# A change to a kernel

A Trainium2 kernel in raw Bass. Each change is traced through the code before it is run; then its result is given, and at the end why.

## The inputs

From the reference program:

~~~python
kernel_name = 'mk_adaln_attn_ffn_d1_seqx_r8_7fe160'
~~~

The reference program's inputs, by name, type and shape:

~~~text
x: float32 [128, 32, 512]
itok_B_0_15: int32 [128]
itok_B_8_3872: int32 [128]
L0_cond_weights: float32 [16, 32, 32]
L0_attn_Wq_c: float32 [192, 512]
L0_attn_bq_c: float32 [192]
L0_attn_Wq_up: float32 [6144, 192]
L0_attn_bq_up: float32 [6144]
L0_attn_Wkv_c: float32 [128, 512]
L0_attn_bkv_c: float32 [128]
L0_attn_Wkv_up: float32 [8192, 64]
L0_attn_bkv_up: float32 [8192]
L0_attn_Wo: float32 [512, 128]
L0_attn_bo: float32 [512]
L0_cond2_log_dt: float32 [32]
L0_cond2_C: float32 [32, 64, 2]
L0_cond2_log_A_real: float32 [32, 64]
L0_cond2_A_imag: float32 [32, 64]
L0_cond2_D: float32 [32]
L0_ffn_qweight: int32 [512, 384]
L0_ffn_weight_scale: float32 [512, 1]
L0_ffn_weight_zero_point: float32 [512, 1]
L0_ffn_bias: float32 [512]
~~~

## The kernel

This version passes the check below. Parts that the changes do not touch are left out, as marked.

~~~python
from contextlib import ExitStack
import math
import concourse.bass as bass
from concourse import mybir
F32 = mybir.dt.float32
F32R = mybir.dt.float32r
I32 = mybir.dt.int32
ALU = mybir.AluOpType
ACT = mybir.ActivationFunctionType
AX = mybir.AxisListType
P = 128
B, C, T = 128, 32, 512
NH = 32
QL, KVL, NOPE, ROPE, VH = 192, 64, 128, 64, 128
QH = NOPE + ROPE
# ... lines 16 to 28 stand in the diff
LN2_LO = math.log(2.0) - LN2_HI
INV_2PI = 1.0 / (2.0 * math.pi)
PI_HI = 6.28125
PI_MID = math.floor((2 * math.pi - PI_HI) * 2.0 ** 20) / 2.0 ** 20
PI_LO = 2 * math.pi - PI_HI - PI_MID
PI_IN = 3.1415925
LA, LC = 16, 32
# ... lines 36 to 40 left out
    def sb(self, name, shape, dt=F32):
        return self.ctx.enter_context(self.nc.sbuf_tensor(name, shape, dt))
# ... lines 43 to 46 left out
def f(ap):
    return ap.bitcast(F32)
def attention_weights(nc, d, w, ps, scratch):
# ... lines 50 to 68 left out
    const_ready = m.sem("const_ready")
    wcT_ready, wcT_high, wcT_done = (m.sem(n) for n in ("wcT_ready", "wcT_high", "wcT_done"))
    fold_ready, fold_high, fold_done = (m.sem(n) for n in ("fold_ready", "fold_high", "fold_done"))
    wvT_ready, wvT_high, wvT_done = (m.sem(n) for n in ("wvT_ready", "wvT_high", "wvT_done"))
# ... lines 73 to 76 left out
    with nc.Block() as block:
        @block.sync
        def _(sp):
            wq_c, wkv_c = d["L0_attn_Wq_c"], d["L0_attn_Wkv_c"]
            sp.dma_start(wc_raw[:, 0, :], wq_c[0:P, :]).then_inc(wc_in, 16)
            sp.dma_start(wc_raw[0:64, 1, :], wq_c[P:QL, :]).then_inc(wc_in, 16)
            sp.dma_start(wc_raw[64:P, 1, :], wq_c[P:QL, :]).then_inc(wc_in, 16)
            sp.dma_start(wc_raw[:, 2, :], wkv_c).then_inc(wc_in, 16)
            wkv = d["L0_attn_Wkv_up"].rearrange("(h n) c -> n h c", h=NH)
            sp.dma_start(wk[:], wkv[0:NOPE]).then_inc(wk_in, 16)
            wq = d["L0_attn_Wq_up"].rearrange("(h n) c -> n h c", h=NH)
            for n in range(2):
                hs = slice(n * NH // 2, (n + 1) * NH // 2)
                sp.dma_start(wq_nope[:, hs, :], wq[0:NOPE, hs]).then_inc((wq_in0, wq_in1)[n], 16)
                sp.dma_start(wq_rope[:, hs, :], wq[NOPE:QH, hs]).then_inc((wq_in0, wq_in1)[n], 16)
            sp.dma_start(wv[:], wkv[NOPE:NOPE + VH]).then_inc(wv_in, 16)
        @block.gpsimd
        def _(pool):
# ... lines 95 to 102 stand in the diff
            pool.affine_select(out=w["ident"][:], in_=w["ident"][:], compare_op=ALU.not_equal, fill=1.0,
                               base=0, pattern=[[-1, P]], channel_multiplier=1).then_inc(ident_ready, 1)
            pool.wait_ge(mix_copied, 2)
            pool.dma_start(scratch["mix"], mixed[:]).then_inc(mix_stored, 16)
            pool.wait_ge(mix_stored, 16)
        @block.tensor
        def _(pe):
            pe.wait_ge(ident_ready, 2)
            pe.wait_ge(wc_in, 64)
            for m_ in range(3):
                for t in range(TT):
                    mm = pe.transpose(ps[:, m_, t * P:(t + 1) * P], wc_raw[:, m_, t * P:(t + 1) * P],
                                      w["ident"][:])
                mm.then_inc(wcT_ready, 1)
# ... lines 117 to 122 left out
            for g in range(QUADS):
# ... lines 124 to 130 left out
                for j in range(4):
                    h = 4 * g + j
                    lat, rope = slice(j * P, j * P + 64), slice(j * P + 64, (j + 1) * P)
                    pe.matmul(ps[:, a, lat], wq_nope[:, h, 0:P], wk[:, h, :], start=True, stop=True)
                    pe.matmul(ps[:, a, rope], wq_rope[:, h, 0:P], w["ident"][0:64, 0:64], start=True, stop=True)
                    for half in (0, 64):
                        out = ps[half:half + 64, b, :]
                        pe.matmul(out[:, lat], wq_nope[:, h, P:QL], wk[:, h, :], start=True, stop=True)
                        mm = pe.matmul(out[:, rope], wq_rope[:, h, P:QL], w["ident"][0:64, 0:64],
                                       start=True, stop=True)
                mm.then_inc(fold_ready, 1)
            pe.wait_ge(wv_in, 16)
            pe.wait_ge(wcT_done, 3)
            pe.wait_ge(const_ready, 1)
            for p in range(NPAIR):
                mm = pe.transpose(ps[:, p // 4, (p % 4) * P:(p % 4 + 1) * P],
                                  wv[:, 2 * p:2 * p + 2, :].rearrange("v h c -> v (h c)"), w["ident"][:])
                if p % 4 == 3:
                    mm.then_inc(wvT_ready, 1)
            pe.wait_ge(bias_in, 16 * 6)
            pe.wait_ge(fold_done, 2 * QUADS)
            pe.transpose(ps[:, 7, 0:NH], bq_raw[:, 0:NOPE], w["ident"][0:NH, 0:NH]).then_inc(bq_turned, 1)
# ... lines 153 to 159 left out
        def _(act):
# ... lines 161 to 163 left out
            act.dma_start(bq_raw[:], d["L0_attn_bq_up"].rearrange("(h n) -> h n", h=NH)).then_inc(bias_in, 16)
            act.dma_start(bkv_raw[:], d["L0_attn_bkv_up"].rearrange("(h n) -> h n", h=NH)).then_inc(bias_in, 16)
            act.dma_start(w["bq_c"][:, 0:1], col(d["L0_attn_bq_c"][0:P])).then_inc(bias_in, 16)
            act.dma_start(w["bq_c"][0:64, 1:2], col(d["L0_attn_bq_c"][P:QL])).then_inc(bias_in, 16)
            act.dma_start(w["bq_c"][64:P, 1:2], col(d["L0_attn_bq_c"][P:QL])).then_inc(bias_in, 16)
            act.dma_start(w["bkv_c"][:], col(d["L0_attn_bkv_c"])).then_inc(bias_in, 16)
            for m_ in range(3):
                act.wait_ge(wcT_ready, m_ + 1)
                act.copy(w["wcT_high"][:, :, m_, :], ps[:, m_, :].rearrange("p (t n) -> p t n", t=TT)).then_inc(wcT_high, 1)
            for g in range(QUADS):
                a, b = 4 + 2 * (g % 2), 5 + 2 * (g % 2)
                act.wait_ge(fold_ready, g + 1)
                act.copy(w["m0_high"][:, g, :], ps[:, a, :]).then_inc(fold_high, 1)
                act.copy(w["m1"][:, g, :], ps[:, b, :]).then_inc(fold_high, 1)
            for n in range(4):
                act.wait_ge(wvT_ready, n + 1)
                act.copy(w["wvT_high"][:, 4 * n:4 * n + 4, :].rearrange("p a n -> p (a n)"), ps[:, n, :]).then_inc(wvT_high, 1)
# ... lines 181 to 187 stand in the diff
            for m_ in range(3):
                dve.wait_ge(wcT_high, m_ + 1)
                dve.tensor_tensor(w["wcT_low"][:, :, m_, :], ps[:, m_, :].rearrange("p (t n) -> p t n", t=TT),
                                  f(w["wcT_high"][:, :, m_, :]), ALU.subtract).then_inc(wcT_done, 1)
            for n in range(2):
                dve.wait_ge(mix_ready, n + 1)
                dve.tensor_copy(mixed[:, n * T:(n + 1) * T], ps[:, 3 + n, :]).then_inc(mix_copied, 1)
            for g in range(QUADS):
                a, b = 4 + 2 * (g % 2), 5 + 2 * (g % 2)
                dve.wait_ge(fold_high, 2 * g + 2)
                dve.tensor_tensor(w["m0_low"][:, g, :], ps[:, a, :], f(w["m0_high"][:, g, :]),
                                  ALU.subtract).then_inc(fold_done, 1)
                dve.tensor_tensor(w["m1"][64:P, g, :], ps[64:P, b, :], f(w["m1"][64:P, g, :]),
                                  ALU.subtract).then_inc(fold_done, 1)
            for n in range(4):
                dve.wait_ge(wvT_high, n + 1)
                dve.tensor_tensor(w["wvT_low"][:, 4 * n:4 * n + 4, :].rearrange("p a n -> p (a n)"), ps[:, n, :],
                                  f(w["wvT_high"][:, 4 * n:4 * n + 4, :].rearrange("p a n -> p (a n)")),
                                  ALU.subtract).then_inc(wvT_done, 1)
            dve.wait_ge(bq_turned, 1)
            dve.tensor_copy(bq_nope[:], ps[:, 7, 0:NH]).then_inc(bq_copied, 1)
            dve.wait_ge(bias_ready, 1)
            dve.tensor_copy(w["m_bias"][:], ps[:, 7, 64:64 + NH]).then_inc(bias_done, 1)
            dve.tensor_copy(w["bv_sum"][:], ps[:, 7, 100:101]).then_inc(bias_done, 1)
            dve.wait_ge(bias_done, 2)
            dve.wait_ge(wvT_done, 4)
            dve.wait_ge(fold_done, 2 * QUADS)
    m.free()
# ... lines 216 to 295 stand in the diff
                pe.matmul(out, lh, rh, start=start, stop=False)
                pe.matmul(out, lh, rl, start=False, stop=False)
                return pe.matmul(out, ll, rh, start=False, stop=stop)
# ... lines 299 to 314 stand in the diff
                        mm = three(out, w["wcT_high"][:, tt, k, :], w["wcT_low"][:, tt, k, :],
                                   h_high[:, tt, :], h_low[:, tt, :], tt == 0, tt == TT - 1)
                    if k == 1:
                        mm.then_inc(s["q_ready"], 1)
# ... lines 319 to 551 stand in the diff
    chain(dve.tensor_scalar(k, x, LOG2E, MAGIC, ALU.mult, ALU.add))
    chain(dve.tensor_scalar(k, k, MAGIC, None, ALU.subtract))
    chain(dve.scalar_tensor_tensor(out=x, in0=k, scalar=-LN2_HI, in1=x, op0=ALU.mult, op1=ALU.add))
    chain(dve.scalar_tensor_tensor(out=x, in0=k, scalar=-LN2_LO, in1=x, op0=ALU.mult, op1=ALU.add))
    chain(dve.tensor_scalar(poly, x, 1.0 / math.factorial(8), None, ALU.mult))
    for c in range(7, 0, -1):
        chain(dve.scalar_tensor_tensor(out=poly, in0=poly, scalar=1.0 / math.factorial(c), in1=x,
                                       op0=ALU.add, op1=ALU.mult))
    chain(dve.tensor_scalar(e2, k, 127.0, None, ALU.add))
    chain(dve.tensor_scalar(e2, e2, 23, None, ALU.logical_shift_left))
    two_k = e2.bitcast(F32)
    chain(dve.scalar_tensor_tensor(out=k, in0=poly, scalar=1.0, in1=two_k, op0=ALU.add, op1=ALU.mult))
    chain(dve.tensor_tensor(poly, poly, two_k, ALU.mult))
    chain(dve.scalar_tensor_tensor(out=poly, in0=two_k, scalar=-1.0, in1=poly, op0=ALU.add, op1=ALU.add))
# ... lines 566 to 572 left out
    for part in (PI_HI, PI_MID, PI_LO):
# ... lines 574 to 580 left out
def convolution_weights(nc, d, w, v, ps, scratch):
# ... lines 582 to 627 left out
    with nc.Block() as block:
        @block.sync
        def _(sp):
            sp.dma_start(log_in[:, 0:NMODE], d["L0_cond2_log_A_real"]).then_inc(s["ssm_in"], 16)
            sp.dma_start(log_in[:, NMODE:NMODE + 1], d["L0_cond2_log_dt"].rearrange("(p a) -> p a", a=1)).then_inc(s["ssm_in"], 16)
            sp.dma_start(a_imag[:], d["L0_cond2_A_imag"]).then_inc(s["ssm_in"], 16)
            sp.dma_start(c_in[:], d["L0_cond2_C"]).then_inc(s["ssm_in"], 16)
            sp.dma_start(d_row[:], d["L0_cond2_D"].rearrange("(a p) -> a p", a=1)).then_inc(s["ssm_in"], 16)
            sp.dma_start(v["bo"][:], d["L0_attn_bo"].partition_broadcast(P)).then_inc(v["bias_in"], 16)
# ... lines 637 to 654 left out
                pool.memset(tile[:, 0:LA], value).then_inc(s["const_ready"], 1)
                pool.memset(tile[:, LA:NL], 0.0).then_inc(s["const_ready"], 1)
                pool.wait_ge(s["const_ready"], 3 + 3 * n + 2)
                pool.memset(tile[0:64, 2 * LA:NL], value).then_inc(s["const_ready"], 1)
                pool.wait_ge(s["const_ready"], 3 + 3 * n + 3)
        @block.tensor
        def _(pe):
            pe.wait_ge(s["wo_in"], 16)
            for t in range(TT):
                mm = pe.transpose(ps[:, 4, t * P:(t + 1) * P], wo_raw[:, t, :], w["ident"][:])
            mm.then_inc(s["woT_ready"], 1)
            pe.wait_ge(s["wf_ready"], TT)
            for t in range(TT):
                for n in range(TT):
                    mm = pe.transpose(ps[:, t, n * P:(n + 1) * P], wf[:, n, t * P:(t + 1) * P], w["ident"][:])
                mm.then_inc(s["wfT_ready"], 1)
            pe.wait_ge(s["par_ready"], 1)
            for n in range(4):
                mm = pe.transpose(ps[:, 5, n * C:(n + 1) * C], par[:, n, :], w["ident"][0:C, 0:C])
            mm.then_inc(s["par_turned"], 1)
            pe.wait_ge(s["gf_ready"], 1)
            for h in range(C):
                mm = pe.matmul(ps[0:LA, 6 + h // 16, (h % 16) * LC:(h % 16 + 1) * LC], g_t[:, h, :],
# ... lines 678 to 791 left out
def channels(nc, d, w, v, ps, scratch, out):
    m = Memory(nc)
    R = 4
# ... lines 795 to 807 left out
    x_in = [m.sem(f"x_in{n}") for n in range(R)]
# ... lines 809 to 827 left out
    with nc.Block() as block:
# ... lines 829 to 870 left out
        def _(pe):
            def step(c, u):
# ... lines 873 to 881 left out
                if on(c - 1):
# ... lines 883 to 886 left out
                    for t in range(TT):
                        mm = pe.transpose(ps[:, 2 + q, t * P:(t + 1) * P], x1[q][:, t * P:(t + 1) * P], w["ident"][:])
                    mm.then_inc(s["b_ready"], 1)
                if on(c - 2):
# ... lines 891 to 895 left out
                    for e in range(TT):
                        mm = pe.matmul(ps[:, 4 + q, e * P:T], toep[g][:, e * P:(e + 1) * P],
                                       x1T[q][:, 0:TT - e, :].rearrange("p t b -> p (t b)"), start=(e == 0),
                                       stop=(e == TT - 1))
                    mm.then_inc(s["conv_ready"], 1)
                if on(c - 3):
# ... lines 902 to 905 left out
                    for t in range(TT):
# ... lines 907 to 909 left out
                        mm = pe.matmul(a, y_low[q][:, t, :], v["wfT_high"][:, t, :], start=False, stop=(t == TT - 1))
                    mm.then_inc(s["f_ready"], 1)
            run(pe, step)
        @block.scalar
        def _(act):
            def split(c, q):
                if past(c, 2):
                    act.wait_ge(s["a_ready"], c - 1)
                act.copy(o_high[q][:], w["o_sum"][:, bass.ds(c, 1), :].rearrange("p a b -> p (a b)")).then_inc(s["oh_done"], 1)
            def step(c, u):
# ... lines 920 to 923 left out
                if on(c - 1):
# ... lines 925 to 928 left out
                    act.copy(x1T[q][:].rearrange("p t b -> p (t b)"), ps[:, 2 + q, :]).then_inc(s["x1T_done"], 1)
                if on(c - 2):
# ... lines 931 to 934 left out
                    act.copy(y_high[q][:], y[q][:]).then_inc(s["yh_done"], 1)
            run(act, step)
        @block.vector
        def _(dve):
            def split(c, q):
                dve.wait_ge(s["oh_done"], c + 1)
                dve.tensor_tensor(o_low[q][:], w["o_sum"][:, bass.ds(c, 1), :].rearrange("p a b -> p (a b)"),
                                  f(o_high[q][:]), ALU.subtract).then_inc(s["ol_done"], 1)
            def step(c, u):
                if isinstance(c, int) and c == 0:
                    split(0, 0)
                if on(c):
# ... lines 947 to 952 left out
                    dve.tensor_tensor(backwards(x1[q]), ps[:, q, :].rearrange("b (t j) -> b t j", t=TT),
                                      x_s[u][:].rearrange("b (t j) -> b t j", t=TT), ALU.add).then_inc(s["x1_done"], 1)
# ... lines 955 to 961 left out
                if on(c + 1):
                    split(c + 1, (u + 1) % 2)
                if on(c - 3):
# ... lines 965 to 968 left out
                        dve.wait_ge(stored[q], (c - 3 - q) * 8)
                    dve.tensor_tensor(res[q][:], ps[:, 6 + q, :], x_s[g][:], ALU.add).then_inc(s["res_done"], 1)
            run(dve, step)
    m.free()
def build(nc, d, out):
# ... lines 974 to 980 stand in the diff
    w = {"ident": whole.sb("ident", [P, P]), "o_sum": whole.sb("o_sum", [VH, C, B])}
    first = Memory(nc)
    for name, shape, dt in (
            ("mix", [P, 2, P], F32), ("bq_c", [P, 2], F32), ("bkv_c", [P, 1], F32), ("m_bias", [P, NH], F32),
# ... lines 985 to 991 stand in the diff
    first.free()
    second = Memory(nc)
    v = {"bias_in": second.sem("ffn_bias_in")}
    for name, shape, dt in (
            ("bo", [P, T], F32), ("fb", [P, T], F32), ("mask", [P, TT, B], F32), ("woT_high", [VH, T], F32R),
            ("woT_low", [VH, T], F32R), ("wfT_high", [P, TT, T], F32R), ("wfT_low", [P, TT, T], F32R)):
        v[name] = second.sb(name, shape, dt)
    convolution_weights(nc, d, w, v, ps, scratch)
    channels(nc, d, w, v, ps, scratch, out)
# ... lines 1001 to 1019 left out
~~~

## The check

Each version is built for the chip and then run in the instruction-level simulator with its race detector on. The run must end, and the outputs must be finite and agree with the reference within bounds. A version can fail by a data race, a semaphore race, a deadlock, NaN or inf, wrong values, a read of memory that it has not written, or a refusal by the build. The simulator fills memory that was never written with NaN and refuses most reads of bytes that still belong to an earlier tile.

## Change 1, to the kernel above

~~~diff
--- before.py
+++ after.py
@@ -16,13 +16,17 @@
 NCOND = 16
 NMODE = 64
 TT = T // P
-CB = 8
-CT = CB * C
-NCH = B // CB
 QUADS = NH // 4
 NPAIR = NH // 2
 SCALE = 1.0 / math.sqrt(QH)
 HALF = T // 2
+SB = 16
+ST = SB * C
+HT = ST // 2
+NS = B // SB
+GH = NH // 2
+GP = GH // 2
+NU = 2 * NS
 MAGIC = 1.5 * 2.0 ** 23
 LOG2E = 1.0 / math.log(2.0)
 LN2_HI = 0.693359375
@@ -95,8 +99,7 @@
             pool.memset(w["ident"][:], 0.0).then_inc(ident_ready, 1)
             pool.memset(ones[:], 1.0).then_inc(const_ready, 1)
             pool.memset(w["mix"][:], 0.0).then_inc(const_ready, 1)
-            pool.memset(w["c_high"][:].bitcast(F32), 0.0).then_inc(const_ready, 1)
-            pool.memset(w["c_low"][:].bitcast(F32), 0.0).then_inc(const_ready, 1)
+            pool.memset(w["c"][:].bitcast(F32), 0.0).then_inc(const_ready, 1)
             pool.iota(row_id[:], pattern=[[0, 1]], base=0, channel_multiplier=1,
                       allow_small_or_imprecise_dtypes=True).then_inc(const_ready, 1)
             pool.wait_ge(ident_ready, 1)
@@ -181,7 +184,7 @@
         @block.vector
         def _(dve):
             dve.wait_ge(cond_in, 32)
-            dve.wait_ge(const_ready, 5)
+            dve.wait_ge(const_ready, 4)
             dve.tensor_copy(cond_f[:], cond_all[:]).then_inc(hot_step, 1)
             dve.wait_ge(hot_step, 1)
             dve.tensor_scalar(one_hot[:], cond_f[:], row_id[:, 0:1], None, ALU.is_equal).then_inc(hot_ready, 1)
@@ -216,80 +219,70 @@
 def attention(nc, d, w, ps, scratch):
     m = Memory(nc)
     x_in = m.sb("x_in", [P, 2, T])
-    q0_high = m.sb("q0_high", [P, CT], F32R)
-    q0_low = m.sb("q0_low", [P, CT], F32R)
-    q1_high = m.sb("q1_high", [P, CT], F32R)
-    q1_low = m.sb("q1_low", [P, CT], F32R)
-    kv = m.sb("kv", [P, CT])
-    qt = m.sb("qt", [P, NH, CT])
-    sc = m.sb("sc", [P, CB, QUADS, C])
-    pT_low = m.sb("pT_low", [P, CB, QUADS, C], F32R)
-    pT_high = m.sb("pT_high", [P, CB, QUADS, C], F32R)
-    z_high = m.sb("z_high", [P, 2, QUADS, CT], F32R)
+    h_high = m.sb("h_high", [P, TT, HT], F32R)
+    h_low = m.sb("h_low", [P, TT, HT], F32R)
+    q0_high = m.sb("q0_high", [P, ST], F32R)
+    q0_low = m.sb("q0_low", [P, ST], F32R)
+    q1_high = m.sb("q1_high", [P, ST], F32R)
+    q1_low = m.sb("q1_low", [P, ST], F32R)
+    kv = m.sb("kv", [P, ST])
+    ctok = m.sb("ctok", [P, 2, 4, KVL])
+    qt = m.sb("qt", [P, GH, ST])
+    pT_high = m.sb("pT_high", [P, 4, 2, GP, C], F32R)
+    z_high = m.sb("z_high", [P, 4, GP, P], F32R)
+    sc_at = -(-nc.sbuf_base // 32) * 32
+    sc = m.sb("sc", [P, 4, 2, GP, C])
+    assert nc.sbuf_base == sc_at + 4 * 8 * GP * C
+    pT_low = nc.alloc_sbuf_tensor_at("pT_low", [P, 4, 2, GP, C], F32R, offset=sc_at)
     z_low_at = -(-nc.sbuf_base // 32) * 32
-    z_low = m.sb("z_low", [P, 2, QUADS, CT], F32R)
-    assert nc.sbuf_base == z_low_at + 4 * 2 * QUADS * CT
-    h_high = z_low[:, 0, 0:4, :]
-    h_low = z_low[:, 0, 4:8, :]
-    ctok = z_low[:, 1, 0, :].rearrange("p (a g c) -> p a g c", a=2, g=2)
-    pT = nc.alloc_sbuf_tensor_at("pT", [P, CB, QUADS, C], F32, offset=z_low_at)
-    row_max = m.sb("row_max", [P, CB, QUADS])
-    row_sum = m.sb("row_sum", [P, CB, QUADS])
-    row_inv = m.sb("row_inv", [P, CB, QUADS])
-    names = ("x_loaded mix_loaded c_stored c_loaded h_ready h_high_done h_low_done q_ready kv_ready "
+    z_low = m.sb("z_low", [P, 4, GP, P], F32R)
+    assert nc.sbuf_base == z_low_at + 4 * 4 * GP * P
+    pT = nc.alloc_sbuf_tensor_at("pT", [P, 4, 2, GP, C], F32, offset=z_low_at + 4 * 2 * GP * P)
+    row_max = m.sb("row_max", [P, 4, 2 * GP])
+    row_sum = m.sb("row_sum", [P, 4, 2 * GP])
+    row_inv = m.sb("row_inv", [P, 4, 2 * GP])
+    names = ("x_loaded mix_loaded c_loaded h_ready h_high_done h_low_done q_ready kv_ready "
              "q_high_done q_done kv_done ct_ready ct_high_done ct_done t_ready qt_done s_ready s_taken max_done "
              "sub_done exp_done sum_done inv_done norm_done turn_done ph_done pl_done z_ready zh_done zl_done "
-             "o_ready o_done").split()
+             "out_done o_done").split()
     s = {n: m.sem(n) for n in names}
-    BT0, BS0, BZ0, BO, BX = 0, 2, 4, 6, 7
-    ZBANK = (BZ0, BZ0 + 1, BT0, BT0 + 1)
-    SP = CB // 2
+    BT, BS, BZ, BO, BX = 0, 2, 4, 6, 7
+    ZBANK = (BZ, BT, BZ, BT)
+    flat = lambda ap: ap.rearrange("p b a n -> p (b a n)")
     with nc.Block() as block:
         @block.sync
         def _(sp):
             x_v = d["x"].rearrange("(g b) c t -> (b c) g t", b=4)
             mix_v = scratch["mix"].rearrange("(g b) (c e) -> b c g e", b=4, c=C)
-            c_st = scratch["lat"].rearrange("(g p) a c -> p a g c", p=P)
             def load_x(i):
-                sp.dma_start(x_in[:], x_v[:, bass.ts(i, 2), :]).then_inc(s["x_loaded"], 16)
+                if i >= 1:
+                    sp.wait_ge(s["h_ready"], 2 * i)
+                sp.dma_start(x_in[:], x_v[:, 2 * i:2 * i + 2, :]).then_inc(s["x_loaded"], 16)
                 for b in range(4):
                     rows = slice(32 * b, 32 * b + 32)
-                    sp.dma_start(w["mix"][rows, :, rows], mix_v[b, :, bass.ts(i, 2), :]).then_inc(s["mix_loaded"], 16)
-            def store_latent(i):
-                sp.wait_ge(s["ct_done"], 1 * i + 1)
-                sp.dma_start(c_st[:, :, bass.ts(i, 2), :], f(ctok)).then_inc(s["c_stored"], 16)
-            load_x(0)
-            sp.wait_ge(s["h_ready"], 2)
-            load_x(1)
-            store_latent(0)
-            def body(i):
-                sp.wait_ge(s["h_ready"], 2 * i + 2)
-                load_x(i + 1)
-                store_latent(i)
-            with sp.Fori(1, NCH - 1) as i:
-                body(i)
-            store_latent(NCH - 1)
+                    sp.dma_start(w["mix"][rows, :, rows], mix_v[b, :, 2 * i:2 * i + 2, :]).then_inc(s["mix_loaded"], 16)
+            def load_latent(k):
+                sp.wait_ge(s["ct_done"], 2 * k + 2)
+                if k >= 1:
+                    sp.wait_ge(s["z_ready"], 8 * k)
+                for b in range(4):
+                    for half in range(2):
+                        row = 64 * (b % 2) + 32 * half
+                        sp.dma_start(f(w["c"][row:row + 32, :, b // 2:8:2, 64 * half:64 * half + 64]),
+                                     ctok[32 * b:32 * b + 32, :, :, :]).then_inc(s["c_loaded"], 16)
+            for k in range(NS):
+                load_x(2 * k)
+                if k >= 1:
+                    load_latent(k - 1)
+                load_x(2 * k + 1)
+            load_latent(NS - 1)
         @block.gpsimd
         def _(pool):
-            c_ld = scratch["lat"].rearrange("(b k) a c -> a k b c", k=C)
-            def load_latent(i, first=False):
-                pool.wait_ge(s["c_stored"], 16 * i + 16)
-                if not first:
-                    pool.wait_ge(s["z_ready"], CB * i)
-                for a, tile in ((0, w["c_high"]), (1, w["c_low"])):
-                    for j in range(4):
-                        pool.dma_start(f(tile[32 * j:32 * j + 32, :, j // 2, 64 * (j % 2):64 * (j % 2) + 64]),
-                                       c_ld[a, :, bass.ts(i, CB), :]).then_inc(s["c_loaded"], 16)
-            def low_probs(i):
-                for n in range(SP):
-                    pool.wait_ge(s["ph_done"], SP * i + n + 1)
-                    v = lambda t: t[:, 2 * n:2 * n + 2, :, :].rearrange("p b a n -> p (b a n)")
-                    pool.tensor_tensor(v(pT_low), v(pT), f(v(pT_high)), ALU.subtract).then_inc(s["pl_done"], 1)
-            load_latent(0, True)
-            low_probs(0)
-            with pool.Fori(1, NCH) as i:
-                load_latent(i)
-                low_probs(i)
+            for u in range(NU):
+                for n in range(4):
+                    pool.wait_ge(s["ph_done"], 4 * u + n + 1)
+                    pool.tensor_tensor(flat(pT_low[:, n]), flat(pT[:, n]), f(flat(pT_high[:, n])),
+                                       ALU.subtract).then_inc(s["pl_done"], 1)
         @block.tensor
         def _(pe):
             def three(out, lh, ll, rh, rl, start=True, stop=True):
@@ -299,16 +292,21 @@
             def mixed_x(i):
                 pe.wait_ge(s["x_loaded"], 16 * i + 16)
                 pe.wait_ge(s["mix_loaded"], 64 * i + 64)
+                if i >= 1:
+                    pe.wait_ge(s["h_low_done"], 2 * i)
                 for n in range(2):
                     for t in range(2):
                         for g in range(2):
                             tt = 2 * n + t
-                            o = t * CT + g * P
-                            mm = pe.matmul(ps[:, BT0 + n, o:o + P], x_in[:, g, tt * P:(tt + 1) * P],
+                            o = t * HT + g * P
+                            mm = pe.matmul(ps[:, BT + n, o:o + P], x_in[:, g, tt * P:(tt + 1) * P],
                                            w["mix"][:, g, :], start=True, stop=True)
                     mm.then_inc(s["h_ready"], 1)
             def project(i):
-                for k, out in ((2, ps[:, BZ0, 0:CT]), (0, ps[:, BX, 0:CT]), (1, ps[:, BX, CT:2 * CT])):
+                if i >= 1:
+                    pe.wait_ge(s["ct_done"], i)
+                    pe.wait_ge(s["q_done"], 2 * i)
+                for k, out in ((2, ps[:, BZ, 0:HT]), (0, ps[:, BX, 0:HT]), (1, ps[:, BX, HT:2 * HT])):
                     for tt in range(TT):
                         if k == 2 and tt % 2 == 0:
                             pe.wait_ge(s["h_low_done"], 2 * i + tt // 2 + 1)
@@ -319,233 +317,273 @@
                     if k == 2:
                         mm.then_inc(s["kv_ready"], 1)
             def turn_latent(i):
-                pe.wait_ge(s["kv_done"], 1 * i + 1)
+                pe.wait_ge(s["kv_done"], i + 1)
                 for g in range(2):
-                    mm = pe.transpose(ps[:, BZ0 + 1, g * P:(g + 1) * P], kv[:, g * P:(g + 1) * P], w["ident"][:])
+                    o = (i % 2) * HT + g * P
+                    mm = pe.transpose(ps[:, BZ + 1, g * P:(g + 1) * P], kv[:, o:o + P], w["ident"][:])
                 mm.then_inc(s["ct_ready"], 1)
-            def fold(i, first):
-                pe.wait_ge(s["q_done"], 2 * i + 2)
-                for p in range(NPAIR):
-                    if not (first and p < 2):
-                        pe.wait_ge(s["qt_done"], NH * i + 2 * (p - 1))
-                    for j in range(2):
-                        h = 2 * p + j
-                        out = ps[:, BT0 + p % 2, j * CT:(j + 1) * CT]
-                        cols = slice((h % 4) * P, (h % 4 + 1) * P)
-                        pe.matmul(out, w["m0_high"][:, h // 4, cols], q0_high[:], start=True, stop=False)
-                        pe.matmul(out, w["m0_high"][:, h // 4, cols], q0_low[:], start=False, stop=False)
-                        pe.matmul(out, w["m0_low"][:, h // 4, cols], q0_high[:], start=False, stop=False)
-                        pe.matmul(out, w["m1"][:, h // 4, cols], q1_high[:], start=False, stop=False)
-                        mm = pe.matmul(out, w["m1"][:, h // 4, cols], q1_low[:], start=False, stop=True)
-                    mm.then_inc(s["t_ready"], 1)
-            def scores(i, first):
-                pe.wait_ge(s["qt_done"], NH * i + NH)
-                for n in range(SP):
-                    if n >= 2 or not first:
-                        pe.wait_ge(s["s_taken"], SP * i + n - 1)
-                    for b in range(2):
-                        tok = slice((2 * n + b) * C, (2 * n + b + 1) * C)
-                        for j in range(4):
-                            mm = pe.matmul(ps[32 * j:32 * j + 32, BS0 + n % 2, b * 256:(b + 1) * 256],
-                                           kv[:, tok], qt[:, j:NH:4, tok], start=True, stop=True)
-                    mm.then_inc(s["s_ready"], 1)
-            def values(i, last):
-                pe.wait_ge(s["c_loaded"], 128 * i + 128)
-                for b in range(CB):
-                    if b % 2 == 0:
-                        pe.wait_ge(s["pl_done"], SP * i + b // 2 + 1)
-                    if b >= 4:
-                        pe.wait_ge(s["zl_done"], CB * i + b - 3)
-                    elif b == 0 and not last:
-                        pe.wait_ge(s["ct_done"], 1 * i + 2)
-                    elif b == 2:
-                        pe.wait_ge(s["qt_done"], NH * i + NH if last else NH * i + 2 * NH)
-                    for p in range(2):
-                        mm = three(ps[:, ZBANK[b % 4], p * 256:(p + 1) * 256], w["c_high"][:, b, p, :],
-                                   w["c_low"][:, b, p, :],
-                                   pT_high[:, b, :, :].rearrange("p a n -> p (a n)"),
-                                   pT_low[:, b, :, :].rearrange("p a n -> p (a n)"))
-                    mm.then_inc(s["z_ready"], 1)
-            def output(i, first, n):
+            def fold(u):
+                k, g = u // 2, u % 2
+                pe.wait_ge(s["q_done"], 4 * k + 4)
+                if u >= 2:
+                    pe.wait_ge(s["zl_done"], 8 * (u - 1))
+                for j in range(GH):
+                    if 16 * u + j >= 2:
+                        pe.wait_ge(s["qt_done"], GH * u + j - 1)
+                    h = GH * g + j
+                    out = ps[:, BT + j % 2, :]
+                    cols = slice((h % 4) * P, (h % 4 + 1) * P)
+                    pe.matmul(out, w["m0_high"][:, h // 4, cols], q0_high[:], start=True, stop=False)
+                    pe.matmul(out, w["m0_high"][:, h // 4, cols], q0_low[:], start=False, stop=False)
+                    pe.matmul(out, w["m0_low"][:, h // 4, cols], q0_high[:], start=False, stop=False)
+                    pe.matmul(out, w["m1"][:, h // 4, cols], q1_high[:], start=False, stop=False)
+                    pe.matmul(out, w["m1"][:, h // 4, cols], q1_low[:], start=False, stop=True).then_inc(s["t_ready"], 1)
+            def scores(u, n):
+                pe.wait_ge(s["qt_done"], GH * u + GH)
+                if 4 * u + n >= 2:
+                    pe.wait_ge(s["s_taken"], 4 * u + n - 1)
+                for b in range(4):
+                    tok = slice((4 * n + b) * C, (4 * n + b + 1) * C)
+                    for half in range(2):
+                        row = 64 * (b % 2) + 32 * half
+                        mm = pe.matmul(ps[row:row + 32, BS + n % 2, (b // 2) * 256:(b // 2 + 1) * 256],
+                                       kv[:, tok], qt[:, half:GH:2, tok], start=True, stop=True)
+                mm.then_inc(s["s_ready"], 1)
+            def values(u, n):
                 if n == 0:
-                    pe.wait_ge(s["zl_done"], CB * i + CB)
-                    if not first:
-                        pe.wait_ge(s["o_done"], 1 * i)
-                for k in range(4 * n, 4 * n + 4):
-                    e, a = k // QUADS, k % QUADS
-                    mm = three(ps[:, BO, 0:CT], w["wvT_high"][:, 2 * a + e, :], w["wvT_low"][:, 2 * a + e, :],
-                               z_high[:, e, a, :], z_low[:, e, a, :], k == 0, k == NPAIR - 1)
+                    pe.wait_ge(s["c_loaded"], 128 * (u // 2) + 128)
+                    pe.wait_ge(s["ct_done"], min(2 * NS, 2 * ((u + 1) // 2) + 2))
+                if n == 1:
+                    pe.wait_ge(s["qt_done"], GH * min(u + 2, NU))
+                if n >= 2:
+                    pe.wait_ge(s["zl_done"], 8 * u + 2 * (n - 1))
+                pe.wait_ge(s["pl_done"], 4 * u + n + 1)
+                for b in range(2):
+                    cols = slice(b * 256, (b + 1) * 256)
+                    for r, (x, y) in enumerate(((0, pT_high), (1, pT_high), (0, pT_low))):
+                        for e in range(2):
+                            rows = slice(64 * e, 64 * e + 64)
+                            mm = pe.matmul(ps[:, ZBANK[n] + e, cols], w["c"][rows, x, 2 * n + b, :],
+                                           y[rows, n, b, :, :].rearrange("p a n -> p (a n)"),
+                                           start=(r == 0), stop=(r == 2))
+                mm.then_inc(s["z_ready"], 1)
+            def output(u, n):
+                k, g = u // 2, u % 2
+                if n == 0:
+                    pe.wait_ge(s["zl_done"], 8 * u + 8)
+                    if g == 0 and k >= 1:
+                        pe.wait_ge(s["o_done"], k)
+                for a in (2 * n, 2 * n + 1):
+                    p = GP * g + a
+                    mm = three(ps[:, BO, :], w["wvT_high"][:, p, :], w["wvT_low"][:, p, :],
+                               z_high[:, :, a, :], z_low[:, :, a, :], p == 0, p == NPAIR - 1)
                 if n == 3:
-                    mm.then_inc(s["o_ready"], 1)
-            def chunk(i, first):
-                fold(i, False)
-                values(i - 1, False)
-                scores(i, False)
-                output(i - 1, first, 0)
-                output(i - 1, first, 1)
-                mixed_x(i + 1)
-                output(i - 1, first, 2)
-                project(i + 1)
-                output(i - 1, first, 3)
-                turn_latent(i + 1)
-            def input_stage(i):
-                mixed_x(i)
-                project(i)
-                turn_latent(i)
-            input_stage(0)
-            fold(0, True)
-            scores(0, True)
-            input_stage(1)
-            chunk(1, True)
-            with pe.Fori(2, NCH - 1) as i:
-                chunk(i, False)
-            fold(NCH - 1, False)
-            values(NCH - 2, False)
-            scores(NCH - 1, False)
+                    mm.then_inc(s["out_done"], 1)
+            mixed_x(0)
+            project(0)
+            mixed_x(1)
+            turn_latent(0)
+            project(1)
+            turn_latent(1)
+            for u in range(NU):
+                fold(u)
+                if u == 0:
+                    for n in range(4):
+                        scores(0, n)
+                    continue
+                values(u - 1, 0)
+                values(u - 1, 1)
+                scores(u, 0)
+                values(u - 1, 2)
+                scores(u, 1)
+                values(u - 1, 3)
+                scores(u, 2)
+                scores(u, 3)
+                output(u - 1, 0)
+                i = u + 1
+                if u % 2 == 1 and i < 2 * NS:
+                    mixed_x(i)
+                    output(u - 1, 1)
+                    project(i)
+                    output(u - 1, 2)
+                    mixed_x(i + 1)
+                    turn_latent(i)
+                    output(u - 1, 3)
+                    project(i + 1)
+                    turn_latent(i + 1)
+                else:
+                    for n in range(1, 4):
+                        output(u - 1, n)
             for n in range(4):
-                output(NCH - 2, False, n)
-            values(NCH - 1, True)
+                values(NU - 1, n)
             for n in range(4):
-                output(NCH - 1, False, n)
+                output(NU - 1, n)
         @block.scalar
         def _(act):
-            def front(i):
+            def mixed_high(i):
                 for n in range(2):
                     act.wait_ge(s["h_ready"], 2 * i + n + 1)
                     act.copy(h_high[:, 2 * n:2 * n + 2, :].rearrange("p a n -> p (a n)"),
-                             ps[:, BT0 + n, :]).then_inc(s["h_high_done"], 1)
-                act.wait_ge(s["kv_ready"], 1 * i + 1)
-                act.activation(kv[:], ps[:, BZ0, 0:CT], ACT.Identity, bias=w["bkv_c"][:, 0:1]).then_inc(s["kv_done"], 1)
-                act.wait_ge(s["q_ready"], 1 * i + 1)
-                act.activation(q0_high[:], ps[:, BX, 0:CT], ACT.Identity,
+                             ps[:, BT + n, :]).then_inc(s["h_high_done"], 1)
+            def projected(i):
+                cols = slice((i % 2) * HT, (i % 2 + 1) * HT)
+                act.wait_ge(s["kv_ready"], i + 1)
+                act.activation(kv[:, cols], ps[:, BZ, 0:HT], ACT.Identity, bias=w["bkv_c"][:, 0:1]).then_inc(s["kv_done"], 1)
+                act.wait_ge(s["q_ready"], i + 1)
+                act.activation(q0_high[:, cols], ps[:, BX, 0:HT], ACT.Identity,
                                bias=w["bq_c"][:, 0:1]).then_inc(s["q_high_done"], 1)
-                act.activation(q1_high[:], ps[:, BX, CT:2 * CT], ACT.Identity,
+                act.activation(q1_high[:, cols], ps[:, BX, HT:2 * HT], ACT.Identity,
                                bias=w["bq_c"][:, 1:2]).then_inc(s["q_high_done"], 1)
-            def latent(i, first=False):
-                act.wait_ge(s["ct_ready"], 1 * i + 1)
-                if not first:
-                    act.wait_ge(s["c_stored"], 16 * i)
-                act.copy(ctok[:, 0], ps[:, BZ0 + 1, 0:2 * P].rearrange("p (g c) -> p g c", g=2)[:, :, 0:64]
-                         ).then_inc(s["ct_high_done"], 1)
-            def fold(i, p0, p1):
-                for p in range(p0, p1):
-                    act.wait_ge(s["t_ready"], NPAIR * i + p + 1)
-                    for j in range(2):
-                        h = 2 * p + j
-                        act.activation(qt[:, h, :], ps[:, BT0 + p % 2, j * CT:(j + 1) * CT], ACT.Identity,
-                                       bias=w["m_bias"][:, h:h + 1]).then_inc(s["qt_done"], 1)
-            def soft(i, n):
-                act.wait_ge(s["sub_done"], SP * i + n + 1)
-                v = sc[:, 2 * n:2 * n + 2, :, :].rearrange("p b a n -> p (b a n)")
-                act.activation(v, v, ACT.Exp, scale=SCALE).then_inc(s["exp_done"], 1)
-            def prob(i, n):
-                act.wait_ge(s["turn_done"], SP * i + n + 1)
-                act.copy(pT_high[:, 2 * n:2 * n + 2, :, :].rearrange("p b a n -> p (b a n)"),
-                         pT[:, 2 * n:2 * n + 2, :, :].rearrange("p b a n -> p (b a n)")).then_inc(s["ph_done"], 1)
-            def values(i):
-                for b in range(CB):
-                    act.wait_ge(s["z_ready"], CB * i + b + 1)
-                    act.copy(z_high[:, :, :, b * C:(b + 1) * C],
-                             ps[:, ZBANK[b % 4], :].rearrange("p (e a n) -> p e a n", e=2, a=QUADS)
+            def latent(i):
+                act.wait_ge(s["ct_ready"], i + 1)
+                if i >= 2:
+                    act.wait_ge(s["c_loaded"], 128 * (i // 2))
+                act.copy(ctok[:, 0, 2 * (i % 2):2 * (i % 2) + 2, :],
+                         ps[:, BZ + 1, 0:2 * P].rearrange("p (g c) -> p g c", g=2)[:, :, 0:64]).then_inc(s["ct_high_done"], 1)
+            def fold(u, j0, j1):
+                for j in range(j0, j1):
+                    h = GH * (u % 2) + j
+                    act.wait_ge(s["t_ready"], GH * u + j + 1)
+                    act.activation(qt[:, j, :], ps[:, BT + j % 2, :], ACT.Identity,
+                                   bias=w["m_bias"][:, h:h + 1]).then_inc(s["qt_done"], 1)
+            def soft(u, n):
+                act.wait_ge(s["sub_done"], 4 * u + n + 1)
+                act.activation(flat(sc[:, n]), flat(sc[:, n]), ACT.Exp, scale=SCALE).then_inc(s["exp_done"], 1)
+            def prob(u, n):
+                act.wait_ge(s["turn_done"], 4 * u + n + 1)
+                act.copy(flat(pT_high[:, n]), flat(pT[:, n])).then_inc(s["ph_done"], 1)
+            def values(u, n):
+                act.wait_ge(s["z_ready"], 4 * u + n + 1)
+                for e in range(2):
+                    act.copy(z_high[:, n].rearrange("p a (b e c) -> p e b a c", b=2, e=2)[:, e],
+                             ps[:, ZBANK[n] + e, :].rearrange("p (b a c) -> p b a c", b=2, a=GP)
                              ).then_inc(s["zh_done"], 1)
-            def output(i):
-                act.wait_ge(s["o_ready"], 1 * i + 1)
-                act.activation(w["o_sum"][:, :, bass.ts(i, CB)].rearrange("p c b -> p b c"),
-                               ps[:, BO, 0:CT].rearrange("p (b c) -> p b c", b=CB), ACT.Identity,
+            def output(k):
+                act.wait_ge(s["out_done"], 2 * k + 2)
+                act.activation(w["o_sum"][:, :, 16 * k:16 * k + 16].rearrange("p c b -> p b c"),
+                               ps[:, BO, :].rearrange("p (b c) -> p b c", b=16), ACT.Identity,
                                bias=w["bv_sum"][:, 0:1]).then_inc(s["o_done"], 1)
-            def soft_and_fold(i):
-                for n in range(SP):
-                    soft(i - 1, n)
-                    fold(i, 2 * n, 2 * n + 2)
-                for n in range(SP):
-                    prob(i - 1, n)
-                    fold(i, 2 * SP + 2 * n, 2 * SP + 2 * n + 2)
-            front(0)
-            latent(0, True)
-            fold(0, 0, NPAIR)
-            front(1)
+            mixed_high(0)
+            projected(0)
+            mixed_high(1)
+            latent(0)
+            projected(1)
             latent(1)
-            with act.Fori(1, NCH - 1) as i:
-                soft_and_fold(i)
-                values(i - 1)
-                front(i + 1)
-                output(i - 1)
-                latent(i + 1)
-            soft_and_fold(NCH - 1)
-            values(NCH - 2)
-            output(NCH - 2)
-            for n in range(SP):
-                soft(NCH - 1, n)
-            for n in range(SP):
-                prob(NCH - 1, n)
-            values(NCH - 1)
-            output(NCH - 1)
-            act.wait_ge(s["o_done"], NCH)
+            for u in range(NU):
+                for n in range(4):
+                    fold(u, 4 * n, 4 * n + 4)
+                    if u >= 1:
+                        prob(u - 1, n)
+                if u >= 1:
+                    for n in range(4):
+                        values(u - 1, n)
+                i = u + 1
+                if u % 2 == 1 and i < 2 * NS:
+                    mixed_high(i)
+                    soft(u, 0)
+                    projected(i)
+                    soft(u, 1)
+                    mixed_high(i + 1)
+                    latent(i)
+                    soft(u, 2)
+                    projected(i + 1)
+                    soft(u, 3)
+                    latent(i + 1)
+                else:
+                    for n in range(4):
+                        soft(u, n)
+                    if u % 2 == 0 and u >= 2:
+                        output(u // 2 - 1)
+            for n in range(4):
+                prob(NU - 1, n)
+            for n in range(4):
+                values(NU - 1, n)
+            output(NS - 1)
+            act.wait_ge(s["o_done"], NS)
         @block.vector
         def _(dve):
-            def front(i, first):
+            wide = lambda ap: ap.unsqueeze(2).broadcast_to([P, 2 * GP, C])
+            rows = lambda n: sc[:, n].rearrange("p b a c -> p (b a) c")
+            def mixed_low(i):
                 for n in range(2):
                     dve.wait_ge(s["h_high_done"], 2 * i + n + 1)
-                    dve.tensor_tensor(h_low[:, 2 * n:2 * n + 2, :].rearrange("p a n -> p (a n)"), ps[:, BT0 + n, :],
+                    dve.tensor_tensor(h_low[:, 2 * n:2 * n + 2, :].rearrange("p a n -> p (a n)"), ps[:, BT + n, :],
                                       f(h_high[:, 2 * n:2 * n + 2, :].rearrange("p a n -> p (a n)")),
                                       ALU.subtract).then_inc(s["h_low_done"], 1)
+            def projected(i):
+                cols = slice((i % 2) * HT, (i % 2 + 1) * HT)
                 dve.wait_ge(s["q_high_done"], 2 * i + 2)
                 for k, (hi, lo) in enumerate(((q0_high, q0_low), (q1_high, q1_low))):
-                    dve.scalar_tensor_tensor(out=lo[:], in0=ps[:, BX, k * CT:(k + 1) * CT],
-                                             scalar=w["bq_c"][:, k:k + 1], in1=f(hi[:]), op0=ALU.add,
+                    dve.scalar_tensor_tensor(out=lo[:, cols], in0=ps[:, BX, k * HT:(k + 1) * HT],
+                                             scalar=w["bq_c"][:, k:k + 1], in1=f(hi[:, cols]), op0=ALU.add,
                                              op1=ALU.subtract).then_inc(s["q_done"], 1)
-                dve.wait_ge(s["ct_high_done"], 1 * i + 1)
-                dve.tensor_tensor(ctok[:, 1], ps[:, BZ0 + 1, 0:2 * P].rearrange("p (g c) -> p g c", g=2)[:, :, 0:64],
-                                  f(ctok[:, 0]), ALU.subtract).then_inc(s["ct_done"], 1)
-            def take_scores(i):
-                for n in range(SP):
-                    dve.wait_ge(s["s_ready"], SP * i + n + 1)
-                    dve.transpose(sc[:, 2 * n:2 * n + 2, :, :].rearrange("p b a n -> p (b a n)"),
-                                  ps[:, BS0 + n % 2, :]).then_inc(s["s_taken"], 1)
-            def softmax(i):
-                part = lambda n: slice(2 * n, 2 * n + 2)
-                wide = lambda ap: ap.unsqueeze(3).broadcast_to([P, 2, QUADS, C])
-                for n in range(SP):
-                    dve.wait_ge(s["s_taken"], SP * i + n + 1)
-                    dve.tensor_reduce(row_max[:, part(n), :], sc[:, part(n), :, :], AX.X, ALU.max).then_inc(s["max_done"], 1)
-                    dve.wait_ge(s["max_done"], SP * i + n + 1)
-                    dve.tensor_tensor(sc[:, part(n), :, :], sc[:, part(n), :, :], wide(row_max[:, part(n), :]),
-                                      ALU.subtract).then_inc(s["sub_done"], 1)
-                for n in range(SP):
-                    dve.wait_ge(s["exp_done"], SP * i + n + 1)
-                    dve.tensor_reduce(row_sum[:, part(n), :], sc[:, part(n), :, :], AX.X, ALU.add).then_inc(s["sum_done"], 1)
-                    dve.wait_ge(s["sum_done"], SP * i + n + 1)
-                    dve.reciprocal(row_inv[:, part(n), :], row_sum[:, part(n), :]).then_inc(s["inv_done"], 1)
-                    dve.wait_ge(s["inv_done"], SP * i + n + 1)
-                    dve.tensor_tensor(sc[:, part(n), :, :], sc[:, part(n), :, :], wide(row_inv[:, part(n), :]),
-                                      ALU.mult).then_inc(s["norm_done"], 1)
-                    dve.wait_ge(s["norm_done"], SP * i + n + 1)
-                    dve.transpose(pT[:, part(n), :, :].rearrange("p b a n -> p (b a n)"),
-                                  sc[:, part(n), :, :].rearrange("p b a n -> p (b a n)")).then_inc(s["turn_done"], 1)
-            def values(i, last=False):
-                for b in range(CB):
-                    dve.wait_ge(s["zh_done"], CB * i + b + 1)
-                    if b == 0:
-                        dve.wait_ge(s["pl_done"], SP * i + SP)
-                    if b == 0 and not last:
-                        dve.wait_ge(s["c_stored"], 16 * i + 32)
-                    sl = slice(b * C, (b + 1) * C)
-                    dve.tensor_tensor(z_low[:, :, :, sl],
-                                      ps[:, ZBANK[b % 4], :].rearrange("p (e a n) -> p e a n", e=2, a=QUADS),
-                                      f(z_high[:, :, :, sl]), ALU.subtract).then_inc(s["zl_done"], 1)
-            front(0, True)
-            take_scores(0)
-            front(1, False)
-            with dve.Fori(1, NCH - 1) as i:
-                softmax(i - 1)
-                values(i - 1)
-                take_scores(i)
-                front(i + 1, False)
-            softmax(NCH - 2)
-            values(NCH - 2)
-            take_scores(NCH - 1)
-            softmax(NCH - 1)
-            values(NCH - 1, True)
+            def latent(i):
+                dve.wait_ge(s["ct_high_done"], i + 1)
+                g = slice(2 * (i % 2), 2 * (i % 2) + 2)
+                dve.tensor_tensor(ctok[:, 1, g, :], ps[:, BZ + 1, 0:2 * P].rearrange("p (g c) -> p g c", g=2)[:, :, 0:64],
+                                  f(ctok[:, 0, g, :]), ALU.subtract).then_inc(s["ct_done"], 1)
+            def take_scores(u, n):
+                dve.wait_ge(s["s_ready"], 4 * u + n + 1)
+                dve.transpose(flat(sc[:, n]), ps[:, BS + n % 2, :]).then_inc(s["s_taken"], 1)
+            def below_max(u, n):
+                dve.wait_ge(s["s_taken"], 4 * u + n + 1)
+                dve.tensor_reduce(row_max[:, n, :], rows(n), AX.X, ALU.max).then_inc(s["max_done"], 1)
+                dve.wait_ge(s["max_done"], 4 * u + n + 1)
+                dve.tensor_tensor(rows(n), rows(n), wide(row_max[:, n, :]), ALU.subtract).then_inc(s["sub_done"], 1)
+            def normalised(u, n):
+                dve.wait_ge(s["exp_done"], 4 * u + n + 1)
+                dve.tensor_reduce(row_sum[:, n, :], rows(n), AX.X, ALU.add).then_inc(s["sum_done"], 1)
+                dve.wait_ge(s["sum_done"], 4 * u + n + 1)
+                dve.reciprocal(row_inv[:, n, :], row_sum[:, n, :]).then_inc(s["inv_done"], 1)
+                dve.wait_ge(s["inv_done"], 4 * u + n + 1)
+                dve.tensor_tensor(rows(n), rows(n), wide(row_inv[:, n, :]), ALU.mult).then_inc(s["norm_done"], 1)
+                dve.wait_ge(s["norm_done"], 4 * u + n + 1)
+                if n == 0 and u >= 1:
+                    dve.wait_ge(s["out_done"], u)
+                dve.transpose(flat(pT[:, n]), flat(sc[:, n])).then_inc(s["turn_done"], 1)
+            def values(u, n):
+                for e in range(2):
+                    dve.wait_ge(s["zh_done"], 8 * u + 2 * n + e + 1)
+                    part = lambda t: t[:, n].rearrange("p a (b e c) -> p e b a c", b=2, e=2)[:, e]
+                    dve.tensor_tensor(part(z_low), ps[:, ZBANK[n] + e, :].rearrange("p (b a c) -> p b a c", b=2, a=GP),
+                                      f(part(z_high)), ALU.subtract).then_inc(s["zl_done"], 1)
+            mixed_low(0)
+            projected(0)
+            mixed_low(1)
+            latent(0)
+            projected(1)
+            latent(1)
+            for u in range(NU):
+                if u >= 1:
+                    values(u - 1, 0)
+                    values(u - 1, 1)
+                take_scores(u, 0)
+                if u >= 1:
+                    values(u - 1, 2)
+                take_scores(u, 1)
+                if u >= 1:
+                    values(u - 1, 3)
+                take_scores(u, 2)
+                take_scores(u, 3)
+                i = u + 1
+                if u % 2 == 1 and i < 2 * NS:
+                    mixed_low(i)
+                    below_max(u, 0)
+                    projected(i)
+                    below_max(u, 1)
+                    mixed_low(i + 1)
+                    latent(i)
+                    below_max(u, 2)
+                    projected(i + 1)
+                    below_max(u, 3)
+                    latent(i + 1)
+                else:
+                    for n in range(4):
+                        below_max(u, n)
+                for n in range(4):
+                    normalised(u, n)
+            for n in range(4):
+                values(NU - 1, n)
     m.free()
 def accurate_exp(dve, chain, x, n, k, e2, poly):
     chain(dve.tensor_scalar(x, x, -87.0, 88.3, ALU.max, ALU.min))
@@ -974,7 +1012,6 @@
     whole = Memory(nc)
     scratch = {
         "mix": nc.dram_tensor("mix_scratch", (B, C * C), F32, kind="Internal").ap(),
-        "lat": nc.dram_tensor("lat_scratch", (B * C, 2, KVL), F32, kind="Internal").ap(),
         "taps": nc.dram_tensor("taps_scratch", (C, KROW), F32, kind="Internal").ap(),
     }
     ps = whole.ctx.enter_context(nc.psum_tensor("ps", [P, 8, 512], F32))
@@ -985,7 +1022,7 @@
             ("bv_sum", [P, 1], F32), ("wcT_high", [P, TT, 3, P], F32R), ("wcT_low", [P, TT, 3, P], F32R),
             ("m0_high", [P, QUADS, 4 * P], F32R), ("m0_low", [P, QUADS, 4 * P], F32R), ("m1", [P, QUADS, 4 * P], F32R),
             ("wvT_high", [P, NPAIR, P], F32R), ("wvT_low", [P, NPAIR, P], F32R),
-            ("c_high", [P, CB, 2, P], F32R), ("c_low", [P, CB, 2, P], F32R)):
+            ("c", [P, 2, 8, P], F32R)):
         w[name] = first.sb(name, shape, dt)
     attention_weights(nc, d, w, ps, scratch)
     attention(nc, d, w, ps, scratch)
~~~

### Trace

1. The diff, hunk by hunk.
 - Constants: CB, CT and NCH go; SB=16, ST=512, HT=256, NS=8, GH=16, GP=8, NU=16 arrive.
 - Weights: `c_high`/`c_low` become `w["c"]` [P,2,8,P]; the `const_ready` wait goes from 5 to 4.
 - Attention buffers: `h_high`, `h_low` and `ctok` become separate tiles; `pT_low` shares bytes with `sc`, and `pT` with half of `z_low`.
 - SP: the latent goes SBUF to SBUF; `c_stored` and the DRAM scratch `lat` go. Pool keeps only the low probabilities.
 - PE, ACT and DVE: loops are unrolled over 16 units; banks are BT 2-3, BS 4-5 minus 2 as printed below, BO 6, BX 7.
 - `build`: `lat` is dropped.

2. Bank names. `BT, BS, BZ, BO, BX = 0, 2, 4, 6, 7` gives BT banks 0-1, BS 2-3 and BZ 4-5, which corrects step 1. `ZBANK = (BZ, BT, BZ, BT)` plus e gives 4/5 and 0/1.

3. `const_ready`. The increments are ones, mix, c and iota, which is four, so the wait of 4 covers them all. The one memset covers both planes of `w["c"]`, so the off-diagonal blocks are zero.

4. Space in bytes per partition. The `w` tiles drop by 8192. Attention was 100096: x_in 4096, q 4096, kv 1024, qt 32768, sc and both pT tiles 24576, z 32768, rows 768. It is now 4096+8192+8192+2048+2048+32768+8192+16384+8192+16384+768 = 107264. That is 7168 more against 8192 less, so the total shrinks and fits.

5. Aliases. `sc` is 4·2·8·32·4 = 8192 bytes, as its assert says. `z_low` is 16384 bytes and `pT` starts at +8192, over z_low n=2,3.
 - Can Pool's `pT_low[n]` hit a live `sc[n]`? It waits for `ph_done`, behind `turn_done`, so the read has ended.
 - Can `take_scores(u+1,n)` overwrite `pT_low[n]` under PE? PE issues values 0,1, scores 0, values 2, scores 1, values 3, scores 2,3. Matmuls complete in program order, so each `s_ready` follows the matching values.
 - Can `z_low[2]` overwrite pT 0,1? Its `z_ready` follows `pl_done` 4u+3; z_low[3] follows 4u+4. Closed.
 - Can `pT` of unit u overwrite z_low of u-1 under output? `dve.wait_ge(s["out_done"], u)` counts outputs 0..u-1. Closed.

6. PSUM. Values(u,0) uses banks 4,5; fold(u+1) has waited `zl_done` 8u, all of values(u-1). At the tail, output(14,0) waited for 120 before values(15,0). The `ct_done` wait is 2 for u=0, 4 for u=1, 4 for u=2 and 16 for u=15, so the latent readers are gone. Values(u,1) waits `qt_done` 16(u+2), capped at 256, so banks 0,1 are free. Values 2 and 3 wait 8u+2 and 8u+4. Project waits `ct_done` i and `q_done` 2i, and output(u-1,0) before it waited all of zl. Fold at j waits 16u+j-1, two banks back. No conflict remains.

7. Accumulation. Within bank 4+e, block b=0 finishes r=0..2 before b=1 starts, so clearing bits harms no open group. The row tiles e=0 (rows 0-63) and e=1 (64-127) write different banks, which meets the row-tile rule in the Trainium skill's PSUM page. BO stays open across two units with only one `p == 0` start.

8. SP order. load_x(0), load_x(1), load_x(2) needs `h_ready` 4; load_latent(0) needs `ct_done` 2; load_x(3) needs 6. Values(0) at PE u=1 needs `c_loaded` 128, reached before mixed_x(2) is required. Next, load_x(4) needs 8, from mixed_x(3) at u=1; load_latent(1) needs `ct_done` 4 and `z_ready` 8, from values(1) at u=2; values(2) at u=3 needs 256. Last, load_latent(7) needs `ct_done` 16 and `z_ready` 56, from values(13) at PE u=14, while values(14) comes at u=15. No cycle.

9. DMA counts. Eight transfers of 16 give 128 per k, and every wait is for the full total. Can the next group fill an earlier count? load_latent(k+1) is held by `z_ready` 8(k+1), past PE's wait, and by `ct_done` 2k+4, past ACT's waits. x and mix are held by `h_ready` 2i. Closed.

10. ACT and DVE order. At odd u both interleave mixed, projected, latent and softmax in one order; soft(u,0) needs below_max(u,0), which DVE issues after mixed_low(i), fed by ACT's mixed_high(i). Prob(u-1) needs normalised(u-1), which waits for output(u-2) at PE loop u-1. `o_done` k for output(2k,0), at PE loop 2k+1, comes from ACT loop 2k. `h_high` is rewritten only after mixed_x(i+1), issued behind project(i). No deadlock.

11. Indices. Source rows 32b go to rows 64(b%2)+32half, slot 2g+b//2. Values reads slot 2n+b with e, so batch 4n+2b+e; scores puts batch 4n+b' at row 64(b'%2), block b'//2. z uses `(b e c)`, so token 64b+32e+c. Head 16g+2a+half matches pair 8g+a. All agree.

12. Dtype of `ctok`. `ctok = m.sb("ctok", [P, 2, 4, KVL])` is F32, while the old one was an F32R view. Does `act.copy(ctok[:, 0, ...])` still round? By its dtype it stores plain fp32, so `ctok[:,1]` becomes about zero. The DMA copies those bits into F32R `w["c"]`. High plus low still equals the latent; what is at risk is only the precision with which an F32R matmul takes unrounded bits. The Trainium skill does not say how it does, and the check's bounds are not printed. Both DMA sides are F32, so there is no cast on the hardware queue.

13. Weighing. Synchronization, banks, space and indices close. The riskiest overlap is `pT` over `z_low`, closed by `out_done` and `pl_done`. The one open point is the unrounded latent, which would appear as wrong values; at most it costs low bits in one stage. The forecast leans to a pass, with wrong values as the alternative.

Verdict before the run: it passes the check (chance of passing: 66 in 100).

### Result

The version passed the check.

## Why change 1 passed

A near version deadlocked:

~~~text
DeadlockException: Deadlock detected!
simulate(): machine quiescent with 41 timeline(s) still parked — deadlock:
  core 0 I-1123: parked on SemWait { wait: SyncWait { sync_type: semaphore, id: 129, ant_name: Some("c_loaded"), wait_mode: sem_ge_imm, wait_value: Some(128), wait_reg: None }, receive_overhead_ns: 12 }
  core 0 I-498: parked on SemWait { wait: SyncWait { sync_type: semaphore, id: 130, ant_name: Some("h_ready"), wait_mode: sem_ge_imm, wait_value: Some(6), wait_reg: None }, receive_overhead_ns: 0 }
[cut]
~~~

From that version to this one:

~~~diff
--- before.py
+++ after.py
@@ -273,7 +273,7 @@
             for k in range(NS):
                 load_x(2 * k)
-                load_x(2 * k + 1)
                 if k >= 1:
                     load_latent(k - 1)
+                load_x(2 * k + 1)
             load_latent(NS - 1)
         @block.gpsimd
~~~

The easiest break was the order of `sp`'s queue, where one stream feeds both the inputs and the latent. The loop issues `load_x(2 * k)`, then `load_latent(k - 1)`, then `load_x(2 * k + 1)`.

At k = 1, `load_x(3)` waits for `h_ready` 6, which only `mixed_x(2)` supplies. PE issues `mixed_x(2)` in its u = 1 trip, after `values(0, 0)`, whose first wait is `c_loaded` 128. With the latent issued first, `load_latent(0)` needs only `ct_done` 2, which the startup stages give. Its 8 transfers of 16 reach 128, PE goes on, and `h_ready` reaches 6.

The near version put `load_x(2 * k + 1)` before `load_latent(k - 1)`. Its message shows that cycle: I-498 is parked on `h_ready` 6, which is `load_x(3)`, and I-1123 on `c_loaded` 128. The latter is most likely PE at `values(0, 0)`; the message names no engine, and ACT's `latent(2)` has the same wait. The rule comes from the code: the waits of one queue are met in issue order, so a producer must not stand behind a wait that is fed by work that comes after its consumer.

The other risks close as traced: `pT` over `z_low` by `out_done` and `pl_done`, and the two row tiles by separate banks.

The trace in hindsight. Step 8 decided it: it set `load_latent(0)` against `load_x(3)` and found 128 reached before `mixed_x(2)` is required, which is where the near version stopped. Step 1's "BT 2-3" is false: BT is banks 0-1, as step 2 corrected; its "BS 4-5 minus 2" comes to banks 2-3, which is right. The byte sums recount to 100096 and 107264, and the semaphore values in steps 6 and 8 hold. Step 12 left open how an F32R matmul treats unrounded latent bits. The result settles that the simulator's output stays within the bounds; it settles nothing about that precision on a chip, which was not run.

To carry over. When a change moves a latent load onto the queue that also loads the inputs, walk that queue in issue order and check that no input load ahead of the latent waits on matmuls that come after the latent's consumer.
